# A change to a kernel

A Trainium2 kernel in raw Bass. Each change is traced through the code before it is run; then its result is given, and at the end why.

## The inputs

The reference program's inputs, by name, type and shape:

~~~text
x: float32 [8, 256, 1024]
itok_B_0_2: int32 [8]
itok_B_0_23: int32 [8]
L0_cond_W: float32 [1024, 1024]
L0_cond_lora_A: float32 [5, 1024, 32]
L0_cond_lora_B_w: float32 [1024, 32]
L1_cond_W: float32 [1024, 1024]
L1_cond_b: float32 [1024]
L1_cond_lora_As: float32 [32, 1024, 16]
L1_cond_lora_Bs: float32 [32, 16, 1024]
~~~

## The kernel

This version passes the check below. Parts that the changes do not touch are left out, as marked.

~~~python
from contextlib import ExitStack
import concourse.bass as bass
from concourse import mybir
F32 = mybir.dt.float32
F32R = mybir.dt.float32r
I32 = mybir.dt.int32
ALU = mybir.AluOpType
COPY = mybir.ActivationFunctionType.Copy
P = 128
LORA0_SCALE = 16 / 32
LORA1_SCALE = 32 / 16
def two_layer_lora_kernel(nc, x, label0, slot1, w0, a0, b0w, w1, bias, a1, b1, out):
    B, S, D = x.shape
    NL, _, R0 = a0.shape
    NS, _, R1 = a1.shape
    KT = D // P
    ST = S // P
    CH = S
    PAIRS = D // CH
    G1 = B * R1
    NC = D + G1
    BLK = NC // 3
    H = D // 2
    UB = 48
    ONE = UB
    assert (S, D, R0, R1, B) == (256, 1024, 32, 16, 8)
    base = (nc.sbuf_base + 31) // 32 * 32
    HK = KT // 2
    V_HI, V_LO = 0, KT * NC * 4
    R_HI, R_LO = 2 * KT * NC * 4, 3 * KT * NC * 4
    LHS_HI = 4 * KT * NC * 4
    GR = P // 32
    RUN = CH // GR
    SLOT = KT * CH * 4
    LHS_LO = LHS_HI + 2 * SLOT
    RAW = LHS_LO + 2 * SLOT
    B0_ST = RAW + 2 * SLOT
    B0_RAW = B0_ST + KT * P * 4
    EYE = B0_RAW + KT * R0 * 4
    U_SUM = EYE + P * 4
    P_HI = U_SUM + 3 * S * 4
    P_LO = P_HI + D * 4
    Y = P_LO + D * 4
    SMALL = Y + 4 * H * 4
    OP = HK * H * 4
    def at(name, shape, dt, offset):
        size = 4
        for n in shape[1:]:
            size *= n
        assert base + offset + size <= nc.sbuf_usable_end
        return nc.alloc_sbuf_tensor_at(name, shape, dt, offset=base + offset)
    v_hi = at("v_hi", [P, KT, NC], F32R, V_HI)
    v_lo = at("v_lo", [P, KT, NC], F32R, V_LO)
    eye = at("eye", [P, P], F32, EYE)
# ... lines 55 to 59 left out
    b0a1_all = at("b0a1_all", [R0, G1], F32, SMALL + 320)
    w1_flat = at("w1_flat", [P, KT * NC], F32, V_LO)
    w1_raw = w1_flat[:, 0:KT * D].rearrange("p (ob i) -> p ob i", i=CH)
    a1_raw = w1_flat[:, KT * D:KT * NC].rearrange("p (t b r) -> p t b r", t=KT, b=B)
    eye_w1 = at("eye_w1", [P, KT, 32], F32, P_HI)
    eye_w0 = at("eye_w0", [P, KT, GR, RUN], F32, Y)
    r_hi = at("r_hi", [P, KT, NC], F32R, R_HI)
    r_lo = at("r_lo", [P, KT, NC], F32R, R_LO)
    lhs_hi = at("lhs_hi", [P, 2, KT, CH], F32R, LHS_HI)
    lhs_lo = at("lhs_lo", [P, 2, KT, CH], F32R, LHS_LO)
    raw = at("raw", [P, 2, KT * CH], F32, RAW)
    b0_st = at("b0_st", [P, KT, P], F32R, B0_ST)
    b0_raw = at("b0_raw", [P, KT, R0], F32, B0_RAW)
    t1_sum = at("t1_sum", [P, HK, H], F32, Y)
# ... lines 74 to 92 left out
    b1_raw = at("b1_raw", [P, D], F32, P_LO)
# ... lines 94 to 97 left out
    with ExitStack() as ctx:
        bank = [ctx.enter_context(nc.psum_tensor(f"bank{n}", [P, 512], F32)) for n in range(8)]
        def sem(name):
            return ctx.enter_context(nc.semaphore(name))
        index_in = sem("index_in")
        b0_in = sem("b0_in")
        w1_in = [sem(f"w1_in{c}") for c in range(3)]
        w0_in = [sem(f"w0_in{g}") for g in range(4)]
        a1_in = sem("a1_in")
        raw_in = [sem(f"raw_in{s}") for s in range(2)]
        bias_in = sem("bias_in")
        a0_in = sem("a0_in")
        b1_in = sem("b1_in")
        y_out = [sem(f"y_out{n}") for n in range(4)]
        index_steps = sem("index_steps")
        eye_steps = sem("eye_steps")
        b0_zero = sem("b0_zero")
        b0_hi_made = sem("b0_hi_made")
        b0_lo_made = sem("b0_lo_made")
        eye_w1_steps = sem("eye_w1_steps")
        eye_w0_steps = sem("eye_w0_steps")
        w1_eyed = sem("w1_eyed")
        w0_eyed = sem("w0_eyed")
        w1_turned = sem("w1_turned")
        r_hi_made = sem("r_hi_made")
        r_lo_made = sem("r_lo_made")
        w0_hi_made = sem("w0_hi_made")
        w0_lo_made = sem("w0_lo_made")
        v_done = sem("v_done")
        v_hi_made = sem("v_hi_made")
# ... lines 128 to 145 left out
        b1_zeroed = sem("b1_zeroed")
# ... lines 147 to 173 left out
        V_ORDER = [(0, 0), (0, 1), (1, 0), (1, 1), (0, 2), (1, 2)]
        V_FIRST = [(0, 0), (1, 0), (0, 1), (1, 1), (0, 2), (1, 2)]
        V_BANK = {(e, c): bank[3 * e + c] for e, c in V_ORDER}
        Q_BANK = [bank[3], bank[4], bank[2]]
        BANK_A, BANK_B, BANK_C, BANK_D, BANK_E, U_BANK = bank[:6]
        TURN_BANK = [bank[6], bank[7]]
        V_ALL = 6 * PAIRS
        R_ORDER = [(c, k) for c in range(3) for k in range(KT)]
        R_COLS = [slice(BLK * c, min(BLK * c + BLK, D)) for c in range(3)]
        A1_MADE = 2 * KT + 1
        R_BANK = [bank[(6, 7, 2, 5)[n % 4] if n < 2 * KT else 6 + n % 2] for n in range(3 * KT)]
        def r_count(c, k):
            return KT * c + k + 1 + (c == 2)
        def v_place(n):
            return V_FIRST[n] if n < 6 else V_ORDER[n % 6]
        C11, C12, C21, C22 = range(4)
        def quarter(t, g):
            return t[:, 0, HK * (g % 2):HK * (g % 2) + HK, P * (g // 2):P * (g // 2) + P]
        def v_part(t, r, c, kk):
            k = HK * r + 2 * kk
            return t[:, k:k + 2, H * c:H * c + H]
        @block.sync
        def _(sp):
            w0_v = w0.rearrange("(p t) (g c q) -> p t g c q", t=KT, g=GR, c=PAIRS)
            raw_w0 = raw[:, :, :].rearrange("p s (t g q) -> p s t g q", t=KT, g=GR)
            def load_w0_part(k):
                for t in (2 * k, 2 * k + 1):
                    sp.dma_start(raw_w0[:, 0, t, :, :], w0_v[:, t, :, 0, :]).then_inc(w0_in[k], 16)
            def load_w0(c):
                for g in range(GR):
                    sp.dma_start(raw_w0[:, c % 2, :, g, :], w0_v[:, :, g, c, :]).then_inc(raw_in[c % 2], 16)
            def load_w1(c):
                rows = R_COLS[c]
                for g in range(GR):
                    src = w1[rows, CH * g:CH * g + CH].rearrange("(ob ol) i -> ol ob i", ol=32)
                    sp.dma_start(w1_raw[32 * g:32 * g + 32, rows.start // 32:rows.stop // 32, :],
                                 src).then_inc(w1_in[c], 16)
            load_w0_part(0)
            sp.dma_start(index[0:1, 0:B], label0.rearrange("(o b) -> o b", o=1)).then_inc(index_in, 16)
            sp.dma_start(index[0:1, B:2 * B], slot1.rearrange("(o b) -> o b", o=1)).then_inc(index_in, 16)
            load_w1(0)
            for k in range(1, 4):
                load_w0_part(k)
            load_w1(1)
            load_w1(2)
            sp.wait_ge(index_steps, 4)
            for b in range(B):
                which = sp.value_load(index_ok[0:1, B + b:B + b + 1], min_val=0, max_val=NS - 1)
                src = a1[bass.DynSlice(which, 1), :, :].rearrange("o (p t) r -> p (o t) r", p=P)
                sp.dma_start(a1_raw[:, :, b, :], src).then_inc(a1_in, 16)
            load_w0(1)
            sp.dma_start(b0_raw[:, :, :], b0w.rearrange("(p t) r -> p t r", p=P)).then_inc(b0_in, 16)
            for c in range(2, PAIRS):
                sp.wait_ge(w0_lo_made, 4 * (c - 1))
                load_w0(c)
            def load_x(b):
                for g in range(GR):
                    src = x[bass.DynSlice(b, 1), :, CH * g:CH * g + CH].rearrange("o (sb sl) i -> sl (o sb) i", sl=32)
                    sp.dma_start(raw[32 * g:32 * g + 32, 0, :].rearrange("p (sb i) -> p sb i", i=CH),
                                 src).then_inc(raw_in[0], 16)
            def load_a0(b):
                lab = sp.value_load(index_ok[0:1, bass.DynSlice(b, 1)], min_val=0, max_val=NL - 1)
                for g in range(GR):
                    src = a0[bass.DynSlice(lab, 1), CH * g:CH * g + CH, :].rearrange(
                        "o (c r e) k -> r (o c) (e k)", c=PAIRS, e=2)
                    sp.dma_start(a0_raw[32 * g:32 * g + 32, :, :].rearrange("p (c e) k -> p c (e k)", e=2),
                                 src).then_inc(a0_in, 16)
            def load_b1(b):
                which = sp.value_load(index_ok[0:1, bass.DynSlice(b + B, 1)], min_val=0, max_val=NS - 1)
                src = b1[bass.DynSlice(which, 1), :, :].rearrange("o r n -> (o r) n")
                sp.dma_start(b1_raw[96:96 + R1, :], src).then_inc(b1_in, 16)
            sp.wait_ge(b0_lo_made, 1)
            load_a0(0)
            sp.wait_ge(b1_zeroed, 1)
            sp.dma_start(b1_raw[96 + R1:97 + R1, :], bias.rearrange("(o n) -> o n", o=1)).then_inc(bias_in, 16)
            load_b1(0)
            sp.wait_ge(w0_lo_made, 12)
            load_x(0)
            sp.wait_ge(x_turned, 4)
            load_x(1)
            def store(b, n):
                sp.wait_ge(c_made[n], b + 1)
                dst = out[bass.DynSlice(b, 1), P * (n // 2):P * (n // 2) + P, H * (n % 2):H * (n % 2) + H]
                sp.dma_start(dst.rearrange("o p n -> (o p) n"), y[:, n, :]).then_inc(y_out[n], 16)
            def next_adapters(b):
                sp.wait_ge(ac_a0l_made, b + 1)
                load_a0(b + 1)
                sp.wait_ge(b1_lo_made, b + 1)
                load_b1(b + 1)
            def next_x(b):
                sp.wait_ge(xt_made, 4 * b + 4)
                load_x(b + 2)
            def batch(b):
                next_adapters(b)
                next_x(b)
                for n in (C11, C22, C12, C21):
                    store(b, n)
# ... lines 271 to 281 left out
            for n in range(4):
                sp.wait_ge(y_out[n], 16 * B)
        @block.gpsimd
        def _(pool):
            nc.gpsimd.memset(eye[:, :], 0.0).then_inc(eye_steps, 1)
            pool.wait_ge(eye_steps, 1)
            nc.gpsimd.affine_select(out=eye[:, :], in_=eye[:, :], compare_op=ALU.not_equal, fill=1.0, base=0,
                                    pattern=[[-1, P]], channel_multiplier=1).then_inc(eye_steps, 1)
            pool.wait_ge(eye_steps, 2)
            def make_eye_w0(c, tiles, count):
                there = eye_w0[:, tiles, :, :]
                nc.gpsimd.memset(there, 0.0).then_inc(eye_w0_steps, 1)
                pool.wait_ge(eye_w0_steps, count + 1)
                nc.gpsimd.affine_select(out=there, in_=there, compare_op=ALU.not_equal, fill=1.0,
                                        base=tiles.start - RUN * c, pattern=[[1, tiles.stop - tiles.start],
                                                                             [-CH, GR], [-1, RUN]],
                                        channel_multiplier=KT).then_inc(eye_w0_steps, 1)
            def add_eye_w0(c, tiles):
                cols = slice(CH * tiles.start, CH * tiles.stop)
                there = raw[:, c % 2, cols]
                eyes = eye_w0[:, tiles, :, :].rearrange("p t g q -> p (t g q)")
                nc.gpsimd.tensor_tensor(there, there, eyes, ALU.add).then_inc(w0_eyed, 1)
            def part(k):
                return slice(2 * k, 2 * k + 2)
            def add_eye_w1(c, parts):
                pool.wait_ge(w1_in[c], 64)
                for n, (g, first, last) in parts:
                    if n:
                        pool.wait_ge(w1_eyed, n)
                    rows = slice(32 * g, 32 * g + 32)
                    start = D * 2 * g + (CH + 32) * first
                    there = w1_flat[rows, start:start + (CH + 32) * (last - first)].rearrange(
                        "p (k w) -> p k w", w=CH + 32)[:, :, 0:32]
                    nc.gpsimd.tensor_tensor(there, there, eye_w1[rows, first:last, :], ALU.add).then_inc(w1_eyed, 1)
            def w0_lo_pool(k):
                pool.wait_ge(w0_hi_made, k + 1)
                nc.gpsimd.tensor_tensor(lhs_lo[:, 0, part(k), :].rearrange("p t (e i) -> p t e i", e=2),
                                        raw[:, 0, 2 * CH * k:2 * CH * k + 2 * CH].rearrange("p (t i e) -> p t e i",
                                                                                            t=2, e=2),
                                        lhs_hi[:, 0, part(k), :].rearrange("p t (e i) -> p t e i",
                                                                           e=2).bitcast(F32),
                                        ALU.subtract).then_inc(w0_lo_made, 1)
            make_eye_w0(0, part(0), 0)
            nc.gpsimd.memset(eye_w1[:, :, :], 0.0).then_inc(eye_w1_steps, 1)
            for g in range(GR):
                pool.wait_ge(eye_w1_steps, g + 1)
                nc.gpsimd.affine_select(out=eye_w1[:, :, :], in_=eye_w1[:, :, :], compare_op=ALU.not_equal, fill=1.0,
                                        base=-32 * g, pattern=[[0, KT], [-1, 32]],
                                        channel_multiplier=1).then_inc(eye_w1_steps, 1)
            pool.wait_ge(w0_in[0], 32)
            pool.wait_ge(eye_w0_steps, 2)
            add_eye_w0(0, part(0))
            for k in range(1, 4):
                make_eye_w0(0, part(k), 2 * k)
            w0_lo_pool(0)
            pool.wait_ge(eye_w1_steps, 5)
            pool.wait_ge(w0_lo_made, 1)
            add_eye_w1(0, [(0, (0, 0, 8)), (1, (1, 0, 4))])
            pool.wait_ge(w1_eyed, 2)
            pool.wait_ge(eye_w0_steps, 8)
            for k in range(1, 4):
                pool.wait_ge(w0_in[k], 32)
                add_eye_w0(0, part(k))
                if k > 1:
                    w0_lo_pool(k - 1)
            w0_lo_pool(3)
            pool.wait_ge(w0_lo_made, 4)
            add_eye_w1(1, [(2, (1, 4, 8)), (3, (2, 0, 8))])
            add_eye_w1(2, [(4, (3, 0, 8))])
            pool.wait_ge(w1_eyed, 5)
            nc.gpsimd.memset(b0_st[:, :, :].bitcast(F32), 0.0).then_inc(b0_zero, 1)
            pool.wait_ge(b0_zero, 1)
            nc.gpsimd.memset(b1_raw[96:128, :], 0.0).then_inc(b1_zeroed, 1)
            pool.wait_ge(b1_zeroed, 1)
            for c in range(1, PAIRS):
                pool.wait_ge(w0_eyed, 3 + c)
                make_eye_w0(c, slice(0, KT), 6 + 2 * c)
                pool.wait_ge(eye_w0_steps, 8 + 2 * c)
                pool.wait_ge(raw_in[c % 2], 64 * (1 + (c == 3)))
                add_eye_w0(c, slice(0, KT))
            pool.wait_ge(w0_eyed, 7)
            def difference(step, total, new, old, kk, made):
                if step:
                    pool.wait_ge(made, 3 * kk + step)
                one, part, op = ((v_part(v_hi, *new, kk).bitcast(F32), v_part(v_hi, *old, kk), ALU.subtract),
                                 (total, v_part(v_lo, *old, kk), ALU.subtract),
                                 (total, v_part(v_lo, *new, kk), ALU.add))[step]
                nc.gpsimd.tensor_tensor(total, one, part.bitcast(F32), op).then_inc(made, 1)
            def t1_step(n):
                kk, step = divmod(n, 3)
                pool.wait_ge(v_lo_made, 12)
                difference(step, t1_sum[:, 2 * kk:2 * kk + 2, :], (0, 1), (0, 0), kk, t1_steps)
            def t3_step(n):
                kk, step = divmod(n, 3)
                pool.wait_ge(v_lo_made, 18 + 6 * kk)
                difference(step, t3_sum[kk][:, :, :], (1, 1), (0, 1), kk, t3_steps)
# ... lines 378 to 381 left out
            def adapter_columns(b):
                cols = bass.DynSlice(b * R1 + D, R1)
                nc.gpsimd.tensor_copy(ac[:, :, R0:UB], v_hi[:, :, cols].bitcast(F32)).then_inc(ac_c_made, 1)
                nc.gpsimd.tensor_copy(ac[:, :, 64 + R0:64 + UB], v_lo[:, :, cols].bitcast(F32)).then_inc(ac_c_made, 1)
            def b0a1_columns(b):
                nc.gpsimd.tensor_copy(b0a1[:, :], b0a1_all[:, bass.DynSlice(b * R1, R1)]).then_inc(ac_c_made, 1)
            def sums(b):
                def total(j, one, other, op):
                    nc.gpsimd.tensor_tensor(s_sum[:, j, :, :], one, other, op).then_inc(s_sum_made, 1)
                pool.wait_ge(xt_made, 4 * b)
                total(0, xt[:, 2, :, :], xt[:, 3, :, :], ALU.add)
                pool.wait_ge(s_sum_made, 4 * b - 3)
                total(1, s_sum[:, 0, :, :], xt[:, 0, :, :], ALU.subtract)
                total(2, xt[:, 0, :, :], xt[:, 2, :, :], ALU.subtract)
                pool.wait_ge(s_sum_made, 4 * b - 2)
                total(3, xt[:, 1, :, :], s_sum[:, 1, :, :], ALU.subtract)
# ... lines 398 to 400 left out
            pool.wait_ge(q_done, 3)
            nc.gpsimd.memset(ac[:, :, :].bitcast(F32), 0.0).then_inc(ac_zeroed, 1)
            pool.wait_ge(v_lo_made, V_ALL)
            pool.wait_ge(ac_zeroed, 1)
            adapter_columns(0)
            pool.wait_ge(ac_c_made, 2)
            nc.gpsimd.memset(u_st[32:64, :].bitcast(F32), 1.0).then_inc(u_zeroed, 1)
            pool.wait_ge(u_zeroed, 1)
            nc.gpsimd.memset(u_st[96:128, :].bitcast(F32), 0.0).then_inc(u_zeroed, 1)
            pool.wait_ge(u_zeroed, 2)
            pool.wait_ge(q_made, 3)
            nc.gpsimd.tensor_copy(b0a1_all[:, :], q[:, D:NC]).then_inc(b0a1_all_made, 1)
            pool.wait_ge(b0a1_all_made, 1)
            b0a1_columns(0)
# ... lines 415 to 421 left out
            def batch(b):
                pool.wait_ge(u_done, b + 1)
                adapter_columns(b + 1)
                pool.wait_ge(corr_done, b + 1)
                b0a1_columns(b + 1)
                for j in range(4):
                    pool.wait_ge(s_lo_made[j], b)
                sums(b + 1)
# ... lines 430 to 432 left out
        def _(act):
            def copy(out_ap, in_ap, made, scale=1.0):
                nc.scalar.activation(out_ap, in_ap, COPY, scale=scale).then_inc(made, 1)
            def w0_hi(c, g):
                act.wait_ge(w0_eyed, g + 1 if c == 0 else c + 4)
                copy(lhs_hi[:, c % 2, 2 * g:2 * g + 2, :].rearrange("p t (e i) -> p t e i", e=2),
                     raw[:, c % 2, 2 * CH * g:2 * CH * g + 2 * CH].rearrange("p (t i e) -> p t e i", t=2, e=2),
                     w0_hi_made)
            for n, (c, k) in enumerate(R_ORDER):
                if c == 0 and k % 2 == 0:
                    w0_hi(0, k // 2)
                if n == 2 * KT:
                    act.wait_ge(a1_in, 16 * B)
                    copy(r_hi[:, :, D:NC], a1_raw.rearrange("p t b r -> p t (b r)"), r_hi_made,
                         LORA1_SCALE)
                act.wait_ge(w1_turned, n + 1)
                cols = R_COLS[c]
                copy(r_hi[:, k, cols], R_BANK[n][:, 0:cols.stop - cols.start], r_hi_made)
            act.wait_ge(b0_in, 16)
            act.wait_ge(b0_zero, 1)
            copy(b0_st[:, :, 0:R0], b0_raw[:, :, :], b0_hi_made)
            act.wait_ge(raw_in[1], 64)
            for g in range(4):
                w0_hi(1, g)
            for n in range(V_ALL):
                e, c = v_place(n)
                it = 2 * (n // 6) + e
                act.wait_ge(v_done, n + 1)
                copy(v_hi[:, it, BLK * c:BLK * c + BLK], V_BANK[e, c][:, 0:BLK], v_hi_made)
                if n % 6 == 5 and n // 6 + 2 < PAIRS:
                    pair = n // 6 + 2
                    act.wait_ge(raw_in[pair % 2], 64 * (1 + pair % 2))
                    for g in range(4):
                        w0_hi(pair, g)
                if n == 6 * 3 - 1:
                    for g in range(4):
# ... lines 469 to 471 left out
            def t_high(j, kk, total):
                copy(t_hi[:, j, 2 * kk:2 * kk + 2, :], total, t_hi_made[j])
            def a0_high(b):
                act.wait_ge(a0_in, 64 * b + 64)
                copy(ac[:, :, 0:R0], a0_raw[:, :, :], ac_a0h_made)
            def b1_high(b):
                act.wait_ge(b1_in, 16 * b + 16)
                copy(p_hi[32:64, :], b1_raw[96:128, :], b1_hi_made)
                copy(p_hi[96:128, :], b1_raw[96:128, :], b1_hi_made)
            def a_high(b, g):
                act.wait_ge(xt_made, 4 * b - 3 + g)
                copy(quarter(lhs_hi, g), xt[:, g, :, :], a_hi_made[g])
            def s_high(b, j):
                act.wait_ge(s_sum_made, 4 * b - 3 + j)
                copy(s_hi[:, j, :, :], s_sum[:, j, :, :], s_hi_made[j])
# ... lines 487 to 566 left out
        def _(dve):
            def tt(out_ap, one, other, op, made):
                nc.vector.tensor_tensor(out_ap, one, other, op).then_inc(made, 1)
            def w0_lo(c, g):
                dve.wait_ge(w0_hi_made, 4 * c + g + 1)
                part = lhs_lo[:, c % 2, 2 * g:2 * g + 2, :].rearrange("p t (e i) -> p t e i", e=2)
                hi = lhs_hi[:, c % 2, 2 * g:2 * g + 2, :].rearrange("p t (e i) -> p t e i", e=2).bitcast(F32)
                tt(part, raw[:, c % 2, 2 * CH * g:2 * CH * g + 2 * CH].rearrange("p (t i e) -> p t e i", t=2, e=2),
                   hi, ALU.subtract, w0_lo_made)
            def adapter_numbers():
                dve.wait_ge(index_in, 32)
                nc.vector.tensor_copy(index_f[:, :], index[:, :]).then_inc(index_steps, 1)
                dve.wait_ge(index_steps, 1)
                for n, (lo, hi) in ((NL, (0, B)), (NS, (B, 2 * B))):
                    last = nc.vector.tensor_scalar(index_wrap[:, lo:hi], index_f[:, lo:hi], 0.0, float(n),
                                                   ALU.is_lt, ALU.mult)
                last.then_inc(index_steps, 1)
                dve.wait_ge(index_steps, 2)
                tt(index_f[:, :], index_f[:, :], index_wrap[:, :], ALU.add, index_steps)
                dve.wait_ge(index_steps, 3)
                for n, (lo, hi) in ((NL, (0, B)), (NS, (B, 2 * B))):
                    last = nc.vector.tensor_scalar(index_ok[:, lo:hi], index_f[:, lo:hi], 0.0, float(n - 1),
                                                   ALU.max, ALU.min)
                last.then_inc(index_steps, 1)
            def turn_w1(n):
                c, k = R_ORDER[n]
                cols = R_COLS[c]
                if k == 0:
                    dve.wait_ge(w1_in[c], 64)
                    dve.wait_ge(w1_eyed, (2, 4, 5)[c])
                before = [m for m in range(n) if R_BANK[m] is R_BANK[n]]
                if before:
                    dve.wait_ge(r_lo_made, r_count(*R_ORDER[before[-1]]))
                src = w1_raw[:, cols.start // 32:cols.stop // 32, :].rearrange("p ob (r k) -> p k ob r", k=KT)[:, k]
                nc.vector.transpose(
                    R_BANK[n][:, 0:cols.stop - cols.start].rearrange("p (ob ol) -> p ob ol",
                                                                            ol=32).bitcast(I32),
                    src.bitcast(I32)).then_inc(w1_turned, 1)
            adapter_numbers()
            turn_w1(0)
            for n, (c, k) in enumerate(R_ORDER):
                if n == 2 * KT:
                    dve.wait_ge(r_hi_made, A1_MADE)
                    nc.vector.scalar_tensor_tensor(out=r_lo[:, :, D:NC],
                                                   in0=a1_raw.rearrange("p t b r -> p t (b r)"),
                                                   scalar=LORA1_SCALE, in1=r_hi[:, :, D:NC].bitcast(F32),
# ... lines 613 to 615 left out
                dve.wait_ge(r_hi_made, r_count(c, k))
                cols = R_COLS[c]
                tt(r_lo[:, k, cols], R_BANK[n][:, 0:cols.stop - cols.start], r_hi[:, k, cols].bitcast(F32),
                   ALU.subtract, r_lo_made)
            dve.wait_ge(b0_hi_made, 1)
            tt(b0_st[:, :, 64:64 + R0], b0_raw[:, :, :], b0_st[:, :, 0:R0].bitcast(F32), ALU.subtract, b0_lo_made)
            for g in range(4):
                w0_lo(1, g)
            def turn_x(g, turned, made):
                rows = raw[:, 0, D * (g // 2):D * (g // 2) + D].rearrange("p (sb c r e) -> p sb c e r", sb=GR, c=PAIRS,
                                                                       e=2)
                for half in range(2):
                    c = 2 * (g % 2) + half
                    last = nc.vector.transpose(
                        turned[:, 2 * half:2 * half + 2, :].rearrange("p e (sb s) -> p sb e s", sb=GR).bitcast(I32),
                        rows[:, :, c, :, :].bitcast(I32))
                last.then_inc(made, 1)
            def t2_step(n):
                kk, step = divmod(n, 2)
                total = t2_sum[:, 2 * kk:2 * kk + 2, :]
                if step == 0:
                    dve.wait_ge(t1_steps, 3 * kk + 3)
                    dve.wait_ge(v_lo_made, 18 + 6 * kk)
                    tt(total, v_part(v_hi, 1, 1, kk).bitcast(F32), t1_sum[:, 2 * kk:2 * kk + 2, :], ALU.subtract,
                       t2_steps)
                else:
                    dve.wait_ge(t2_steps, 2 * kk + 1)
                    tt(total, total, v_part(v_lo, 1, 1, kk).bitcast(F32), ALU.add, t2_steps)
            def t4_step(n):
                kk, step = divmod(n, 2)
                total = t4_sum[:, 2 * kk:2 * kk + 2, :]
                if step == 0:
                    dve.wait_ge(t2_steps, 2 * kk + 2)
                    tt(total, v_part(v_hi, 1, 0, kk).bitcast(F32), t2_sum[:, 2 * kk:2 * kk + 2, :], ALU.subtract,
                       t4_steps)
                else:
                    dve.wait_ge(t4_steps, 2 * kk + 1)
                    tt(total, total, v_part(v_lo, 1, 0, kk).bitcast(F32), ALU.add, t4_steps)
            for n in range(V_ALL):
# ... lines 655 to 657 left out
                v_block = v_hi[:, it, BLK * c:BLK * c + BLK].bitcast(F32)
                tt(v_lo[:, it, BLK * c:BLK * c + BLK], V_BANK[e, c][:, 0:BLK], v_block, ALU.subtract, v_lo_made)
                if n == 19 or n == 20:
                    t2_step(n - 19)
                if n % 6 == 5 and n // 6 + 2 < PAIRS:
                    for g in range(4):
                        w0_lo(n // 6 + 2, g)
                if n == 6 * 3 - 1:
                    turn_banks = [TURN_BANK[g][:, :].rearrange("p (t s) -> p t s", t=HK) for g in range(2)]
                    dve.wait_ge(raw_in[0], 128)
                    turn_x(0, turn_banks[0], x_turned)
                    for g in range(4):
                        if g < 3:
# ... lines 671 to 673 left out
                        dve.wait_ge(a_hi_made[g], 1)
                        tt(quarter(lhs_lo, g), TURN_BANK[g % 2][:, :].rearrange("p (t s) -> p t s", t=HK),
                           quarter(lhs_hi, g).bitcast(F32), ALU.subtract, a_lo_made[g])
            def t_low(j, kk, total):
                dve.wait_ge(t_hi_made[j], kk + 1)
                tt(t_lo[:, j, 2 * kk:2 * kk + 2, :], total, t_hi[:, j, 2 * kk:2 * kk + 2, :].bitcast(F32),
                   ALU.subtract, t_lo_made[j])
            def a0_low(b):
                dve.wait_ge(ac_a0h_made, b + 1)
                tt(ac[:, :, 64:64 + R0], a0_raw[:, :, :], ac[:, :, 0:R0].bitcast(F32), ALU.subtract, ac_a0l_made)
            def b1_low(b):
                dve.wait_ge(b1_hi_made, 2 * b + 2)
                tt(p_lo[32:64, :], b1_raw[96:128, :], p_hi[96:128, :].bitcast(F32), ALU.subtract, b1_lo_made)
            def a_low(b, g):
                dve.wait_ge(a_hi_made[g], b + 1)
                tt(quarter(lhs_lo, g), xt[:, g, :, :], quarter(lhs_hi, g).bitcast(F32), ALU.subtract, a_lo_made[g])
            def s_low(b, j):
                dve.wait_ge(s_hi_made[j], b)
                tt(s_lo[:, j, :, :], s_sum[:, j, :, :], s_hi[:, j, :, :].bitcast(F32), ALU.subtract, s_lo_made[j])
            def turn_next(b, quarters):
                dve.wait_ge(raw_in[0], 64 * b + 128)
                for g in quarters:
                    dve.wait_ge(a_lo_made[g], b)
                    turn_x(g, xt[:, g, :, :], xt_made)
            def u_total(b):
                dve.wait_ge(u_part_made, b + 1)
                tt(u_sum[:, :], U_BANK[0:64, 0:S], u_part[:, :], ALU.add, u_sum_made)
            def h_and_low(b):
                dve.wait_ge(corr_done, b + 1)
                tt(u_sum[32:UB, :], BANK_E[32:UB, 0:S], u_sum[32:UB, :], ALU.add, h_made)
                dve.wait_ge(u_hi_made, b + 1)
                tt(u_st[64:64 + UB, :], u_sum[0:UB, :], u_st[0:UB, :].bitcast(F32), ALU.subtract, u_lo_made)
# ... lines 706 to 709 left out
            for c in range(3):
                dve.wait_ge(q_part_made, c + 1)
                nc.vector.scalar_tensor_tensor(out=q[:, BLK * c:BLK * c + BLK], in0=Q_BANK[c][0:R0, 0:BLK],
                                               scalar=LORA0_SCALE, in1=q_part[:, BLK * c:BLK * c + BLK],
                                               op0=ALU.mult, op1=ALU.add).then_inc(q_made, 1)
            a0_low(0)
            turn_next(1, range(2))
# ... lines 717 to 735 left out
            dve.wait_ge(c_done[C12], 1)
            nc.vector.tensor_copy(y[:, C12, :], BANK_B[:, :]).then_inc(c_made[C12], 1)
            for j in (1, 0, 2, 3):
                s_low(1, j)
            dve.wait_ge(c_done[C22], 1)
            nc.vector.tensor_copy(y[:, C22, :], BANK_D[:, :]).then_inc(c_made[C22], 1)
            a_low(1, 2)
            def batch(b, final):
# ... lines 744 to 772 left out
                def quarter_out(n, ps, other):
                    dve.wait_ge(c_done[n], b + 1)
                    dve.wait_ge(y_out[n], 16 * b)
                    tt(y[:, n, :], ps[:, :], other[:, :], ALU.add, c_made[n])
# ... lines 777 to 788 left out
        def _(pe):
            def mm(ps, lhsT, rhs, start, stop, more=False):
                return nc.tensor.matmul(ps, lhsT, rhs, start=start, stop=stop, skip_group_check=more)
            def chunk_products(parts, slot, cols, k, rhs_cols):
                hi = lhs_hi[:, slot, k, cols]
                lo = lhs_lo[:, slot, k, cols]
                for ps, rc in zip(parts, rhs_cols):
                    mm(ps, hi, r_hi[:, k, rc], k == 0, False)
                    mm(ps, hi, r_lo[:, k, rc], False, False)
                return [mm(ps, lo, r_hi[:, k, rc], False, k == KT - 1) for ps, rc in zip(parts, rhs_cols)]
            def warm_up(turns):
                for n in range(turns):
                    nc.tensor.transpose(bank[4][:, P * (n % 4):P * (n % 4) + P], eye[:, :], eye[:, :])
            blk = [slice(BLK * c, BLK * c + BLK) for c in range(3)]
            pair_cols = [slice(P * e, P * e + P) for e in range(2)]
            pe.wait_ge(eye_steps, 2)
            warm_up(40)
            for c in range(3):
                if c == 2:
                    pe.wait_ge(r_lo_made, A1_MADE)
                for k in range(KT):
                    pe.wait_ge(r_lo_made, r_count(c, k))
                    if c == 0 and k % 2 == 0:
                        pe.wait_ge(w0_lo_made, k // 2 + 1)
                    for e in range(2):
                        done = chunk_products([V_BANK[e, c][:, 0:BLK]], 0, pair_cols[e], k, blk[c:c + 1])
                        if k == KT - 1:
                            done[0].then_inc(v_done, 1)
            for pair in range(1, PAIRS):
                pe.wait_ge(w0_lo_made, 4 * pair + 4)
                for cs, e in (((0, 1), 0), ((0, 1), 1), ((2,), 0), ((2,), 1)):
                    before = V_FIRST if pair == 1 else V_ORDER
                    pe.wait_ge(v_lo_made, 6 * (pair - 1) + max(before.index((e, c)) for c in cs) + 1)
                    for k in range(KT):
                        done = chunk_products([V_BANK[e, c][:, 0:BLK] for c in cs], pair % 2, pair_cols[e], k,
                                              [blk[c] for c in cs])
                    for d in done:
                        d.then_inc(v_done, 1)
            pe.wait_ge(b0_lo_made, 1)
            for c in range(3):
                pe.wait_ge(v_lo_made, 6 * (PAIRS - 1) + (3, 4, 5)[c])
                for k in range(KT):
                    mm(Q_BANK[c][:, 0:BLK], b0_st[:, k, :], r_hi[:, k, blk[c]], k == 0, False)
                    last = mm(Q_BANK[c][:, 0:BLK], b0_st[:, k, :], r_lo[:, k, blk[c]], False, k == KT - 1)
                last.then_inc(q_done, 1)
            halves = [slice(0, H), slice(H, D)]
            def u_product():
                for k in range(KT):
                    mm(U_BANK[:, 0:S], ac[:, k, :], lhs_hi[:, 0, k, :], k == 0, False)
                    done = mm(U_BANK[:, 0:S], ac[:, k, :], lhs_lo[:, 0, k, :], False, k == KT - 1)
                done.then_inc(u_done, 1)
            def corr():
                mm(BANK_E[32:UB, 0:S], b0a1[:, :], u_sum[0:R0, :], True, True).then_inc(corr_done, 1)
            def low_rank(ps, t, h, done, start=False, on_top=False):
                rows = slice(P * t, P * t + P)
                mm(ps[:, :], u_st[0:64, rows], p_lo[0:64, halves[h]], start, False, on_top)
                mm(ps[:, :], u_st[:, rows], p_hi[:, halves[h]], False, True, on_top).then_inc(done, 1)
            def plain(t, ks):
                for k in ks:
                    hi = lhs_hi[:, 0, k, P * t:P * t + P]
                    lo = lhs_lo[:, 0, k, P * t:P * t + P]
                    for h in range(2):
                        mm(bank[2 * t + h][:, :], hi, v_hi[:, k, halves[h]], k == 0, False)
                        mm(bank[2 * t + h][:, :], hi, v_lo[:, k, halves[h]], False, False)
                    for h in range(2):
                        mm(bank[2 * t + h][:, :], lo, v_hi[:, k, halves[h]], False, False)
# ... lines 855 to 877 left out
            def product(ps, left, right, start, done=None):
                for k in range(HK):
                    (a_h, a_l), (b_h, b_l) = left(k), right(k)
                    mm(ps[:, :], a_h, b_h, start and k == 0, False, not start)
                    mm(ps[:, :], a_h, b_l, False, False, not start)
                    last = mm(ps[:, :], a_l, b_h, False, k == HK - 1, not start)
                if done is not None:
                    last.then_inc(done, 1)
            def a_of(g):
                def left(k):
                    kt, rows = HK * (g % 2) + k, slice(P * (g // 2), P * (g // 2) + P)
                    return lhs_hi[:, 0, kt, rows], lhs_lo[:, 0, kt, rows]
                return left
            def s_of(j):
                return lambda k: (s_hi[:, j - 1, k, :], s_lo[:, j - 1, k, :])
            def b_of(r, c):
                return lambda k: (v_hi[:, HK * r + k, halves[c]], v_lo[:, HK * r + k, halves[c]])
            def t_of(j):
                return lambda k: (t_hi[:, j - 1, k, :], t_lo[:, j - 1, k, :])
# ... lines 897 to 944 left out
_INS = ["x", "itok_B_0_2", "itok_B_0_23", "L0_cond_W", "L0_cond_lora_A", "L0_cond_lora_B_w",
        "L1_cond_W", "L1_cond_b", "L1_cond_lora_As", "L1_cond_lora_Bs"]
def kernel(**inputs):
# ... lines 948 to 954 left out
    for name in _INS:
        a = _np.ascontiguousarray(inputs[name])
        arrays[f"in_{name}"] = a
        args.append(nc.dram_tensor(f"in_{name}", a.shape, _mybir.dt.from_np(a.dtype), kind="ExternalInput").ap())
    out = nc.dram_tensor("out", inputs["x"].shape, _mybir.dt.float32, kind="ExternalOutput").ap()
# ... lines 960 to 963 left out
~~~

## The check

Each version is built for the chip and then run in the instruction-level simulator with its race detector on. The run must end, and the outputs must be finite and agree with the reference within bounds. A version can fail by a data race, a semaphore race, a deadlock, NaN or inf, wrong values, a read of memory that it has not written, or a refusal by the build. The simulator fills memory that was never written with NaN and refuses most reads of bytes that still belong to an earlier tile. The race detector takes semaphore waits and drains, with what follows from them, as order. Queue order serves between TensorE's matmuls and transposes, except in the row-tile case below; on another engine it does not order a compute instruction's write after an earlier compute instruction's read, whatever the distance. It also counts as data races, when nothing orders them, two engines on one PSUM bank and 32-partition quadrant, reads included; two matmuls from different row tiles of one tiling mode into one bank and quadrant; and two Pool instructions in which different Q7 cores both read or both write the same 16 partitions, the cores being counted from each operand's start partition. A wait on an engine's compute instruction covers its earlier compute instructions. Most reads of SBUF or PSUM bytes last written under another tensor's name are refused, padding included.

## Change 1, to the kernel above

~~~diff
--- before.py
+++ after.py
@@ -61,7 +61,6 @@
     w1_flat = at("w1_flat", [P, KT * NC], F32, V_LO)
     w1_raw = w1_flat[:, 0:KT * D].rearrange("p (ob i) -> p ob i", i=CH)
     a1_raw = w1_flat[:, KT * D:KT * NC].rearrange("p (t b r) -> p t b r", t=KT, b=B)
-    eye_w1 = at("eye_w1", [P, KT, 32], F32, P_HI)
     eye_w0 = at("eye_w0", [P, KT, GR, RUN], F32, Y)
     r_hi = at("r_hi", [P, KT, NC], F32R, R_HI)
     r_lo = at("r_lo", [P, KT, NC], F32R, R_LO)
@@ -104,7 +103,7 @@
         w1_in = [sem(f"w1_in{c}") for c in range(3)]
         w0_in = [sem(f"w0_in{g}") for g in range(4)]
         a1_in = sem("a1_in")
-        raw_in = [sem(f"raw_in{s}") for s in range(2)]
+        x_in = sem("x_in")
         bias_in = sem("bias_in")
         a0_in = sem("a0_in")
         b1_in = sem("b1_in")
@@ -114,8 +113,9 @@
         b0_zero = sem("b0_zero")
         b0_hi_made = sem("b0_hi_made")
         b0_lo_made = sem("b0_lo_made")
-        eye_w1_steps = sem("eye_w1_steps")
+        w1_half_eyed = sem("w1_half_eyed")
         eye_w0_steps = sem("eye_w0_steps")
+        eye_w0_zeroed = sem("eye_w0_zeroed")
         w1_eyed = sem("w1_eyed")
         w0_eyed = sem("w0_eyed")
         w1_turned = sem("w1_turned")
@@ -196,24 +196,21 @@
         def _(sp):
             w0_v = w0.rearrange("(p t) (g c q) -> p t g c q", t=KT, g=GR, c=PAIRS)
             raw_w0 = raw[:, :, :].rearrange("p s (t g q) -> p s t g q", t=KT, g=GR)
-            def load_w0_part(k):
-                for t in (2 * k, 2 * k + 1):
-                    sp.dma_start(raw_w0[:, 0, t, :, :], w0_v[:, t, :, 0, :]).then_inc(w0_in[k], 16)
-            def load_w0(c):
-                for g in range(GR):
-                    sp.dma_start(raw_w0[:, c % 2, :, g, :], w0_v[:, :, g, c, :]).then_inc(raw_in[c % 2], 16)
+            def load_w0(c, parts):
+                for k in parts:
+                    for t in (2 * k, 2 * k + 1):
+                        sp.dma_start(raw_w0[:, c % 2, t, :, :], w0_v[:, t, :, c, :]).then_inc(w0_in[k], 16)
             def load_w1(c):
                 rows = R_COLS[c]
                 for g in range(GR):
                     src = w1[rows, CH * g:CH * g + CH].rearrange("(ob ol) i -> ol ob i", ol=32)
                     sp.dma_start(w1_raw[32 * g:32 * g + 32, rows.start // 32:rows.stop // 32, :],
                                  src).then_inc(w1_in[c], 16)
-            load_w0_part(0)
+            load_w0(0, [0])
             sp.dma_start(index[0:1, 0:B], label0.rearrange("(o b) -> o b", o=1)).then_inc(index_in, 16)
             sp.dma_start(index[0:1, B:2 * B], slot1.rearrange("(o b) -> o b", o=1)).then_inc(index_in, 16)
             load_w1(0)
-            for k in range(1, 4):
-                load_w0_part(k)
+            load_w0(0, range(1, 4))
             load_w1(1)
             load_w1(2)
             sp.wait_ge(index_steps, 4)
@@ -221,16 +218,16 @@
                 which = sp.value_load(index_ok[0:1, B + b:B + b + 1], min_val=0, max_val=NS - 1)
                 src = a1[bass.DynSlice(which, 1), :, :].rearrange("o (p t) r -> p (o t) r", p=P)
                 sp.dma_start(a1_raw[:, :, b, :], src).then_inc(a1_in, 16)
-            load_w0(1)
+            load_w0(1, range(4))
             sp.dma_start(b0_raw[:, :, :], b0w.rearrange("(p t) r -> p t r", p=P)).then_inc(b0_in, 16)
             for c in range(2, PAIRS):
                 sp.wait_ge(w0_lo_made, 4 * (c - 1))
-                load_w0(c)
+                load_w0(c, range(4))
             def load_x(b):
                 for g in range(GR):
                     src = x[bass.DynSlice(b, 1), :, CH * g:CH * g + CH].rearrange("o (sb sl) i -> sl (o sb) i", sl=32)
                     sp.dma_start(raw[32 * g:32 * g + 32, 0, :].rearrange("p (sb i) -> p sb i", i=CH),
-                                 src).then_inc(raw_in[0], 16)
+                                 src).then_inc(x_in, 16)
             def load_a0(b):
                 lab = sp.value_load(index_ok[0:1, bass.DynSlice(b, 1)], min_val=0, max_val=NL - 1)
                 for g in range(GR):
@@ -288,31 +285,19 @@
             nc.gpsimd.affine_select(out=eye[:, :], in_=eye[:, :], compare_op=ALU.not_equal, fill=1.0, base=0,
                                     pattern=[[-1, P]], channel_multiplier=1).then_inc(eye_steps, 1)
             pool.wait_ge(eye_steps, 2)
-            def make_eye_w0(c, tiles, count):
+            def make_eye_w0(c, tiles):
                 there = eye_w0[:, tiles, :, :]
-                nc.gpsimd.memset(there, 0.0).then_inc(eye_w0_steps, 1)
-                pool.wait_ge(eye_w0_steps, count + 1)
                 nc.gpsimd.affine_select(out=there, in_=there, compare_op=ALU.not_equal, fill=1.0,
                                         base=tiles.start - RUN * c, pattern=[[1, tiles.stop - tiles.start],
                                                                              [-CH, GR], [-1, RUN]],
                                         channel_multiplier=KT).then_inc(eye_w0_steps, 1)
-            def add_eye_w0(c, tiles):
-                cols = slice(CH * tiles.start, CH * tiles.stop)
-                there = raw[:, c % 2, cols]
-                eyes = eye_w0[:, tiles, :, :].rearrange("p t g q -> p (t g q)")
-                nc.gpsimd.tensor_tensor(there, there, eyes, ALU.add).then_inc(w0_eyed, 1)
             def part(k):
                 return slice(2 * k, 2 * k + 2)
-            def add_eye_w1(c, parts):
-                pool.wait_ge(w1_in[c], 64)
-                for n, (g, first, last) in parts:
-                    if n:
-                        pool.wait_ge(w1_eyed, n)
-                    rows = slice(32 * g, 32 * g + 32)
-                    start = D * 2 * g + (CH + 32) * first
-                    there = w1_flat[rows, start:start + (CH + 32) * (last - first)].rearrange(
-                        "p (k w) -> p k w", w=CH + 32)[:, :, 0:32]
-                    nc.gpsimd.tensor_tensor(there, there, eye_w1[rows, first:last, :], ALU.add).then_inc(w1_eyed, 1)
+            def add_eye_w0(c, k):
+                pool.wait_ge(w0_in[k], 32 * (c + 1))
+                there = raw[:, c % 2, 2 * CH * k:2 * CH * k + 2 * CH]
+                nc.gpsimd.tensor_tensor(there, there, eye_w0[:, part(k), :, :].rearrange("p t g q -> p (t g q)"),
+                                        ALU.add).then_inc(w0_eyed, 1)
             def w0_lo_pool(k):
                 pool.wait_ge(w0_hi_made, k + 1)
                 nc.gpsimd.tensor_tensor(lhs_lo[:, 0, part(k), :].rearrange("p t (e i) -> p t e i", e=2),
@@ -321,45 +306,34 @@
                                         lhs_hi[:, 0, part(k), :].rearrange("p t (e i) -> p t e i",
                                                                            e=2).bitcast(F32),
                                         ALU.subtract).then_inc(w0_lo_made, 1)
-            make_eye_w0(0, part(0), 0)
-            nc.gpsimd.memset(eye_w1[:, :, :], 0.0).then_inc(eye_w1_steps, 1)
-            for g in range(GR):
-                pool.wait_ge(eye_w1_steps, g + 1)
-                nc.gpsimd.affine_select(out=eye_w1[:, :, :], in_=eye_w1[:, :, :], compare_op=ALU.not_equal, fill=1.0,
-                                        base=-32 * g, pattern=[[0, KT], [-1, 32]],
-                                        channel_multiplier=1).then_inc(eye_w1_steps, 1)
-            pool.wait_ge(w0_in[0], 32)
-            pool.wait_ge(eye_w0_steps, 2)
-            add_eye_w0(0, part(0))
+            pool.wait_ge(eye_w0_zeroed, 1)
+            make_eye_w0(0, part(0))
+            pool.wait_ge(eye_w0_steps, 1)
+            add_eye_w0(0, 0)
             for k in range(1, 4):
-                make_eye_w0(0, part(k), 2 * k)
+                make_eye_w0(0, part(k))
             w0_lo_pool(0)
-            pool.wait_ge(eye_w1_steps, 5)
-            pool.wait_ge(w0_lo_made, 1)
-            add_eye_w1(0, [(0, (0, 0, 8)), (1, (1, 0, 4))])
-            pool.wait_ge(w1_eyed, 2)
-            pool.wait_ge(eye_w0_steps, 8)
+            pool.wait_ge(eye_w0_steps, 4)
             for k in range(1, 4):
-                pool.wait_ge(w0_in[k], 32)
-                add_eye_w0(0, part(k))
+                add_eye_w0(0, k)
                 if k > 1:
                     w0_lo_pool(k - 1)
             w0_lo_pool(3)
-            pool.wait_ge(w0_lo_made, 4)
-            add_eye_w1(1, [(2, (1, 4, 8)), (3, (2, 0, 8))])
-            add_eye_w1(2, [(4, (3, 0, 8))])
-            pool.wait_ge(w1_eyed, 5)
-            nc.gpsimd.memset(b0_st[:, :, :].bitcast(F32), 0.0).then_inc(b0_zero, 1)
-            pool.wait_ge(b0_zero, 1)
-            nc.gpsimd.memset(b1_raw[96:128, :], 0.0).then_inc(b1_zeroed, 1)
-            pool.wait_ge(b1_zeroed, 1)
             for c in range(1, PAIRS):
-                pool.wait_ge(w0_eyed, 3 + c)
-                make_eye_w0(c, slice(0, KT), 6 + 2 * c)
-                pool.wait_ge(eye_w0_steps, 8 + 2 * c)
-                pool.wait_ge(raw_in[c % 2], 64 * (1 + (c == 3)))
-                add_eye_w0(c, slice(0, KT))
-            pool.wait_ge(w0_eyed, 7)
+                pool.wait_ge(w0_eyed, 4 * c)
+                nc.gpsimd.memset(eye_w0[:, :, :, :], 0.0).then_inc(eye_w0_zeroed, 1)
+                pool.wait_ge(eye_w0_zeroed, c + 1)
+                make_eye_w0(c, slice(0, KT))
+                pool.wait_ge(eye_w0_steps, 4 + c)
+                for k in range(4):
+                    add_eye_w0(c, k)
+                if c == 1:
+                    nc.gpsimd.memset(b0_st[:, :, :].bitcast(F32), 0.0).then_inc(b0_zero, 1)
+                    pool.wait_ge(b0_zero, 1)
+                    pool.wait_ge(w0_eyed, 8)
+                    nc.gpsimd.memset(b1_raw[96:128, :], 0.0).then_inc(b1_zeroed, 1)
+                    pool.wait_ge(b1_zeroed, 1)
+            pool.wait_ge(w0_eyed, 16)
             def difference(step, total, new, old, kk, made):
                 if step:
                     pool.wait_ge(made, 3 * kk + step)
@@ -434,7 +408,7 @@
             def copy(out_ap, in_ap, made, scale=1.0):
                 nc.scalar.activation(out_ap, in_ap, COPY, scale=scale).then_inc(made, 1)
             def w0_hi(c, g):
-                act.wait_ge(w0_eyed, g + 1 if c == 0 else c + 4)
+                act.wait_ge(w0_eyed, 4 * c + g + 1)
                 copy(lhs_hi[:, c % 2, 2 * g:2 * g + 2, :].rearrange("p t (e i) -> p t e i", e=2),
                      raw[:, c % 2, 2 * CH * g:2 * CH * g + 2 * CH].rearrange("p (t i e) -> p t e i", t=2, e=2),
                      w0_hi_made)
@@ -448,12 +422,11 @@
                 act.wait_ge(w1_turned, n + 1)
                 cols = R_COLS[c]
                 copy(r_hi[:, k, cols], R_BANK[n][:, 0:cols.stop - cols.start], r_hi_made)
+            for g in range(4):
+                w0_hi(1, g)
             act.wait_ge(b0_in, 16)
             act.wait_ge(b0_zero, 1)
             copy(b0_st[:, :, 0:R0], b0_raw[:, :, :], b0_hi_made)
-            act.wait_ge(raw_in[1], 64)
-            for g in range(4):
-                w0_hi(1, g)
             for n in range(V_ALL):
                 e, c = v_place(n)
                 it = 2 * (n // 6) + e
@@ -461,7 +434,6 @@
                 copy(v_hi[:, it, BLK * c:BLK * c + BLK], V_BANK[e, c][:, 0:BLK], v_hi_made)
                 if n % 6 == 5 and n // 6 + 2 < PAIRS:
                     pair = n // 6 + 2
-                    act.wait_ge(raw_in[pair % 2], 64 * (1 + pair % 2))
                     for g in range(4):
                         w0_hi(pair, g)
                 if n == 6 * 3 - 1:
@@ -588,12 +560,24 @@
                     last = nc.vector.tensor_scalar(index_ok[:, lo:hi], index_f[:, lo:hi], 0.0, float(n - 1),
                                                    ALU.max, ALU.min)
                 last.then_inc(index_steps, 1)
+            def add_eye_w1(c):
+                parts = [[(0, 0, 8), (1, 0, 4)], [(1, 4, 8), (2, 0, 8)], [(3, 0, 8)]][c]
+                for n, (g, first, last) in enumerate(parts):
+                    rows = slice(32 * g, 32 * g + 32)
+                    start = D * 2 * g + (CH + 32) * first
+                    there = w1_flat[rows, start:start + (CH + 32) * (last - first)].rearrange(
+                        "p (k w) -> p k w", w=CH + 32)[:, :, 0:32]
+                    tt(there, there, eye[rows, rows].unsqueeze(1).to_broadcast([32, last - first, 32]), ALU.add,
+                       w1_eyed if n == len(parts) - 1 else w1_half_eyed)
             def turn_w1(n):
                 c, k = R_ORDER[n]
                 cols = R_COLS[c]
                 if k == 0:
                     dve.wait_ge(w1_in[c], 64)
-                    dve.wait_ge(w1_eyed, (2, 4, 5)[c])
+                    add_eye_w1(c)
+                    dve.wait_ge(w1_eyed, c + 1)
+                    if c < 2:
+                        dve.wait_ge(w1_half_eyed, c + 1)
                 before = [m for m in range(n) if R_BANK[m] is R_BANK[n]]
                 if before:
                     dve.wait_ge(r_lo_made, r_count(*R_ORDER[before[-1]]))
@@ -602,7 +586,9 @@
                     R_BANK[n][:, 0:cols.stop - cols.start].rearrange("p (ob ol) -> p ob ol",
                                                                             ol=32).bitcast(I32),
                     src.bitcast(I32)).then_inc(w1_turned, 1)
+            nc.vector.memset(eye_w0[:, :, :, :], 0.0).then_inc(eye_w0_zeroed, 1)
             adapter_numbers()
+            dve.wait_ge(eye_steps, 2)
             turn_w1(0)
             for n, (c, k) in enumerate(R_ORDER):
                 if n == 2 * KT:
@@ -617,10 +603,10 @@
                 cols = R_COLS[c]
                 tt(r_lo[:, k, cols], R_BANK[n][:, 0:cols.stop - cols.start], r_hi[:, k, cols].bitcast(F32),
                    ALU.subtract, r_lo_made)
+            for g in range(4):
+                w0_lo(1, g)
             dve.wait_ge(b0_hi_made, 1)
             tt(b0_st[:, :, 64:64 + R0], b0_raw[:, :, :], b0_st[:, :, 0:R0].bitcast(F32), ALU.subtract, b0_lo_made)
-            for g in range(4):
-                w0_lo(1, g)
             def turn_x(g, turned, made):
                 rows = raw[:, 0, D * (g // 2):D * (g // 2) + D].rearrange("p (sb c r e) -> p sb c e r", sb=GR, c=PAIRS,
                                                                        e=2)
@@ -664,7 +650,7 @@
                         w0_lo(n // 6 + 2, g)
                 if n == 6 * 3 - 1:
                     turn_banks = [TURN_BANK[g][:, :].rearrange("p (t s) -> p t s", t=HK) for g in range(2)]
-                    dve.wait_ge(raw_in[0], 128)
+                    dve.wait_ge(x_in, 64)
                     turn_x(0, turn_banks[0], x_turned)
                     for g in range(4):
                         if g < 3:
@@ -691,7 +677,7 @@
                 dve.wait_ge(s_hi_made[j], b)
                 tt(s_lo[:, j, :, :], s_sum[:, j, :, :], s_hi[:, j, :, :].bitcast(F32), ALU.subtract, s_lo_made[j])
             def turn_next(b, quarters):
-                dve.wait_ge(raw_in[0], 64 * b + 128)
+                dve.wait_ge(x_in, 64 * b + 64)
                 for g in quarters:
                     dve.wait_ge(a_lo_made[g], b)
                     turn_x(g, xt[:, g, :, :], xt_made)
@@ -802,7 +788,7 @@
             blk = [slice(BLK * c, BLK * c + BLK) for c in range(3)]
             pair_cols = [slice(P * e, P * e + P) for e in range(2)]
             pe.wait_ge(eye_steps, 2)
-            warm_up(40)
+            warm_up(66)
             for c in range(3):
                 if c == 2:
                     pe.wait_ge(r_lo_made, A1_MADE)
@@ -815,11 +801,12 @@
                         if k == KT - 1:
                             done[0].then_inc(v_done, 1)
             for pair in range(1, PAIRS):
-                pe.wait_ge(w0_lo_made, 4 * pair + 4)
                 for cs, e in (((0, 1), 0), ((0, 1), 1), ((2,), 0), ((2,), 1)):
                     before = V_FIRST if pair == 1 else V_ORDER
                     pe.wait_ge(v_lo_made, 6 * (pair - 1) + max(before.index((e, c)) for c in cs) + 1)
                     for k in range(KT):
+                        if cs[0] == 0 and e == 0 and k % 2 == 0:
+                            pe.wait_ge(w0_lo_made, 4 * pair + k // 2 + 1)
                         done = chunk_products([V_BANK[e, c][:, 0:BLK] for c in cs], pair % 2, pair_cols[e], k,
                                               [blk[c] for c in cs])
                     for d in done:
~~~

### Trace

1. The diff, hunk by hunk.
 - `eye_w1` (P_HI) is removed.
 - Semaphores: `raw_in[0..1]` becomes `x_in`, `eye_w1_steps` becomes `w1_half_eyed`, and `eye_w0_zeroed` is new.
 - SP: `load_w0(c, parts)` loads every chunk by two-tile parts, all counted on `w0_in[k]`; `load_x` counts on `x_in`.
 - Pool: `make_eye_w0` loses its memset; `add_eye_w0(c, k)` waits `w0_in[k] >= 32 * (c + 1)`; the eye_w1 work goes; the `b0_st` and `b1_raw` memsets move into `c == 1`.
 - ACT: `w0_hi` waits `4 * c + g + 1`; chunk 1 goes before b0; the `raw_in` waits go.
 - DVE: adds the identity to w1 from `eye`, memsets `eye_w0`, moves `w0_lo(1, g)` before b0, waits on `x_in`.
 - PE: 66 warm-up turns; `w0_lo_made` waits move inside the k loop.

2. Who fills `eye_w0` first? DVE issues `nc.vector.memset(eye_w0...)` with `eye_w0_zeroed` +1; Pool does `pool.wait_ge(eye_w0_zeroed, 1)` before the first `affine_select`. For c=1 Pool waits `w0_eyed >= 4` (all four chunk-0 adds have read it), memsets, waits `eye_w0_zeroed >= 2`, selects, waits `eye_w0_steps >= 5`. For c=3 the numbers are 12, 4 and 7. Chunk 0 needs steps 1, then 4, and four selects supply them. The later user of Y, `t1_sum`, comes after `w0_eyed >= 16`. Write, read and reuse are all ordered.

3. Is the w1 identity on DVE sound? `turn_w1(0)` waits `w1_in[0] >= 64`, and `dve.wait_ge(eye_steps, 2)` stands before it. For c=0, parts (0,0,8) and (1,0,4): the first increments `w1_half_eyed`, the second `w1_eyed`. The transpose waits for `w1_eyed >= 1` and `w1_half_eyed >= 1`. For c=1 both reach 2. For c=2 one part brings `w1_eyed` to 3. Both SBUF inputs start at partition 32g, so the two-quadrant hazard in the Trainium skill's VectorE page is not met. Columns for g=1: start 2048, last used element 2048 + 288*3 + 31 = 2943, inside chunk 0's 12*256 = 3072. Each partial add lies on its own partitions, so the two adds do not overlap.

4. Does the moved ACT/DVE order make a cycle? Pool at c=1 needs `w0_in[k] >= 64`, which SP issues after only `index_steps >= 4`. Then ACT's `w0_hi(1, g)` waits `w0_eyed` 5 to 8, DVE's `w0_lo(1, g)` waits `w0_hi_made` 5 to 8, and `w0_lo_made` reaches 8. Chunk 2 is issued at `w0_lo_made >= 4`, chunk 3 at 8. Pool's b0_st memset follows its own chunk-1 adds and waits on nothing from ACT; ACT's b0 copy then goes. No ring of waits appears.

5. Can DVE's chunk-1 increments of `w0_lo_made` stand in for Pool's chunk-0 ones? DVE's first waits `w0_hi_made >= 5`, ACT's fifth waits `w0_eyed >= 5`, and Pool issued `w0_lo_pool(3)` before that add. A wait on an engine's compute instruction covers its earlier compute instructions, so Pool's four come first.

6. PE: pair 1 with cs=(0,1), e=0 waits 5, 6, 7, 8 at k = 0, 2, 4, 6; the other three passes follow in the same stream. Pair 3 waits 13 to 16, which `w0_lo(3, g)` supplies. The 66 warm-up transposes write `bank[4]`, on TensorE before its own products. This part holds.

7. `x_in`: load_x(0) gives 64 and DVE waits 64; `load_x(1)` is issued after `x_turned >= 4`, which follows that wait; `turn_next(1)` waits 128. One batch's increments at a time are open. `load_x(0)` overwrites raw slot 0 after `w0_lo_made >= 12`, when chunk 2 is consumed.

8. `w0_in[k]`: can increments of different chunks meet one wait? Take k=0. Chunk 0 issues two DMAs (t=0, t=1), +16 each. SP then issues index, w1 and the remaining loads, and stops only at `sp.wait_ge(index_steps, 4)`. That count comes from DVE's `adapter_numbers`, which waits `index_in >= 32` alone. The a1 loads have no further wait, and `load_w0(1, range(4))` puts two more +16 DMAs on `w0_in[0]`. Nothing from Pool, ACT or `w0_in` stands between.

9. The waiter is `pool.wait_ge(w0_in[k], 32 * (c + 1))`, 32 for chunk 0. Four DMAs may be open, total 64. The value 32 is also reached by 16 from t=0 of chunk 0 plus 16 from t=0 of chunk 1, with t=1 of chunk 0 not landed. Does queue order exclude that? The Trainium skill's DMA page says completion is not FIFO per issuing engine, and that two DMAs in flight on one semaphore can pass a wait before the earlier one has landed. So nothing closes this.

10. The same for a middle trip: chunk 2 is issued after `sp.wait_ge(w0_lo_made, 4)`, which shows only that chunk 0 was consumed. Pool's wait for 64 (chunk 1) may then be met by 32 + 16 of chunk 1 + 16 of chunk 2. Last trip: chunk 3 is issued at `w0_lo_made >= 8`, chunk 1 consumed, while chunk 2 may still be open, so the wait for 96 is loose too.

11. What did the earlier text have? Chunk 0 had `w0_in[k]` to itself; chunks 1 and 3 shared `raw_in[1]`, with chunk 3 issued at `w0_lo_made >= 8`, after chunk 1's wait; chunk 2 and x shared `raw_in[0]`, with x issued at 12. Every older batch had been waited for before the next could increment. The change removes that separation.

12. Consequence: `add_eye_w0(0, 0)` could add to `raw` while t=1 is still being written, which is also a data race. Its cause is the ambiguous wait, which holds on every schedule since the issue is not ordered after the wait. Partly unseen lines do not touch `w0_in` issue or wait in the printed SP and Pool code. Forecast: the detector reports that the `w0_in` wait can be met by different increments, before values matter. The DVE identity and reordered waits look sound.

Verdict before the run: it fails with a semaphore race (chance of passing: 5 in 100).

### Result

The version failed with a semaphore race.

~~~text
SemaphoreRace: SP (I-230) increments semaphore 105:w0_in0 from 32 to 48 and is not ordered after Pool (I-565)'s wait for it >= 32, which can be met by SP (I-95) (incremented it to 16), SP (I-96) (incremented it to 32) and also by SP (I-96) (incremented it to 32) and this update: on hardware the wait may pass after either.
~~~

## Trying a fix

Steps 8 to 10 found this. I-95 and I-96 are chunk 0's two loads, I-565 is Pool's wait in `add_eye_w0(0, 0)`, and I-230 is chunk 1's first load on `w0_in[0]`. Step 10's later chunks need the same separation: one semaphore per raw slot and part.

~~~diff
--- before.py
+++ after.py
@@ -102,5 +102,5 @@
         b0_in = sem("b0_in")
         w1_in = [sem(f"w1_in{c}") for c in range(3)]
-        w0_in = [sem(f"w0_in{g}") for g in range(4)]
+        w0_in = [[sem(f"w0_in{s}_{k}") for k in range(4)] for s in range(2)]
         a1_in = sem("a1_in")
         x_in = sem("x_in")
@@ -200,5 +200,5 @@
                 for k in parts:
                     for t in (2 * k, 2 * k + 1):
-                        sp.dma_start(raw_w0[:, c % 2, t, :, :], w0_v[:, t, :, c, :]).then_inc(w0_in[k], 16)
+                        sp.dma_start(raw_w0[:, c % 2, t, :, :], w0_v[:, t, :, c, :]).then_inc(w0_in[c % 2][k], 16)
             def load_w1(c):
                 rows = R_COLS[c]
@@ -295,5 +295,5 @@
                 return slice(2 * k, 2 * k + 2)
             def add_eye_w0(c, k):
-                pool.wait_ge(w0_in[k], 32 * (c + 1))
+                pool.wait_ge(w0_in[c % 2][k], 32 * (c // 2 + 1))
                 there = raw[:, c % 2, 2 * CH * k:2 * CH * k + 2 * CH]
                 nc.gpsimd.tensor_tensor(there, there, eye_w0[:, part(k), :, :].rearrange("p t g q -> p (t g q)"),
~~~

Chunks 0 and 2 count on one set, 1 and 3 on the other, with waits of 32 and 64. Chunk 2 is issued after `w0_lo_made >= 4` and chunk 3 after 8, which follow Pool's waits for chunks 0 and 1. Four more semaphores are needed, which likely fit. A fault hidden in the moved memsets, the DVE identity or left-out lines is the remaining risk; the printed orders support a pass. Chance of passing: 86 in 100.

The patched version passed the check.

The run confirms that two semaphore sets close the race and that the four extra semaphores fit; the patched version was not run on a chip. The patch cures the fault: chunk 1 can still load before Pool's chunk 0 waits, no wait is added, and no part of the change is given up. The moved memsets and the DVE identity passed along with it, but no run tested them alone. The printed lines show no other place to mend.

## Why change 1 failed

The Trainium skill's DMA page gives the deciding rule: only the full count of one transfer shows that its data landed, and a later transfer in flight on the same semaphore can fill the count meant for an earlier one, since completion is not FIFO. A later transfer's uncounted increment is safe if it is ordered after the wait or after the increments that the wait counted.

The kernel before the change kept chunk 0 on `w0_in` alone and the rest on `raw_in[c % 2]`, whose next batch was issued after the wait for the earlier one.

A run on a chip could go wrong: the skill page records stale reads when two DMAs share a semaphore. Here Pool could add the identity into `raw` before a tile of chunk 0 lands (not run).

The trace in hindsight. The trace's forecast was right. Steps 8 and 9 decided it: SP, held by `index_steps`, could issue chunk 1 before Pool's wait for chunk 0 had passed.

Step 10 holds too: chunk 2 is issued at `w0_lo_made >= 4` and chunk 3 at 8, each before the previous chunk's Pool wait is known to be over. In the patched version the previous chunk counts on the other slot's semaphores, so those two thresholds are enough.

The passing run found no fault in the DVE identity adds, the `eye_w0` reuse, the moved b0 order and the PE waits of steps 2 to 6, or in the `x_in` counts of step 7. Step 12 named a data race on `raw` as a consequence; it goes with the same cure.

To carry over. When several DMA batches are moved onto one semaphore, check that each later batch's increments are ordered after the wait for the earlier batch, or after the increments that this wait counts; a count that adds up is not enough, since DMAs do not complete in issue order.
